# A change to a kernel

A Trainium2 kernel in raw Bass for eight cores. Each change is traced through the code before it is run; then its result is given, and at the end why.

## The inputs

From the reference program:

~~~python
kernel_name = 'mk_recurrent_d1_jaxref_2048_3093e5'
def setup_inputs(seed: int = 0):
    np.random.seed(seed)
    _w = jnp.asarray
    def _L0_attn_setup():
        import jax, jax.numpy as jnp
        import numpy as np
        D_MODEL = 2048
        N_STATE = 256
        RANK = 64
        LEVELS = int(np.log2(N_STATE))
        B, S = (4, 4096)
        def _apply_butterfly(state, A_factors):
            b, s, n = state.shape
            x = state.reshape((b, s) + (2,) * LEVELS)
            for lvl in range(LEVELS):
                ax = 2 + lvl
                x = jnp.moveaxis(jnp.tensordot(x, A_factors[lvl], axes=[[ax], [0]]), -1, ax)
            return x.reshape(b, s, n)
        key = jax.random.key(seed)
        ks = jax.random.split(key, 7)
        u = jax.random.normal(ks[0], (B, S, D_MODEL), dtype=jnp.float32)
        A_factors = jax.random.normal(ks[1], (LEVELS, 2, 2), dtype=jnp.float32)
        A_factors = A_factors / jnp.linalg.norm(A_factors, axis=-1, keepdims=True)
        W_b_rank = jax.random.normal(ks[2], (D_MODEL, RANK), dtype=jnp.float32) * (1.0 / np.sqrt(D_MODEL))
        W_b_state = jax.random.normal(ks[3], (RANK, N_STATE), dtype=jnp.float32) * (1.0 / np.sqrt(RANK))
        W_c_rank = jax.random.normal(ks[4], (N_STATE, RANK), dtype=jnp.float32) * (1.0 / np.sqrt(N_STATE))
        W_c_model = jax.random.normal(ks[5], (RANK, D_MODEL), dtype=jnp.float32) * (1.0 / np.sqrt(RANK))
        D_vec = jax.random.normal(ks[6], (D_MODEL,), dtype=jnp.float32) * 0.02
        return {'u': u, 'A_factors': A_factors, 'W_b_rank': W_b_rank, 'W_b_state': W_b_state, 'W_c_rank': W_c_rank, 'W_c_model': W_c_model, 'D_vec': D_vec}
    _L0_attn_in = _L0_attn_setup()
    def _L0_ffn_setup():
        import jax, jax.numpy as jnp
        import numpy as np
        QMAX = 127.0
        QMIN = -128.0
        key = jax.random.key(seed)
        k1, k2, k3 = jax.random.split(key, 3)
        B, N, D, O = (4, 4096, 2048, 2048)
        x = jax.random.normal(k1, (B, N, D), dtype=jnp.float32)
        weight = jax.random.normal(k2, (O, D), dtype=jnp.float32)
        bias = jax.random.normal(k3, (O,), dtype=jnp.float32)
        return {'x': x, 'weight': weight, 'bias': bias}
    _L0_ffn_in = _L0_ffn_setup()
    _d = {
        "L0_attn_u": _L0_attn_in["u"],
        "L0_attn_A_factors": _L0_attn_in["A_factors"],
        "L0_attn_W_b_rank": _L0_attn_in["W_b_rank"],
        "L0_attn_W_b_state": _L0_attn_in["W_b_state"],
        "L0_attn_W_c_rank": _L0_attn_in["W_c_rank"],
        "L0_attn_W_c_model": _L0_attn_in["W_c_model"],
        "L0_attn_D_vec": _L0_attn_in["D_vec"],
        "L0_ffn_weight": _L0_ffn_in["weight"],
        "L0_ffn_bias": _L0_ffn_in["bias"],
    }
    _x0 = _d["L0_attn_u"]
    _d["L0_attn_u"] = jax.random.normal(jax.random.fold_in(jax.random.key(seed), 1), (8, 4096, 2048), dtype=_x0.dtype)
    del _x0
    return _d
~~~

## The kernel

This version passes the check below.

~~~python
import numpy as np
import concourse.bass as bass
import concourse.mybir as mybir
from concourse.bass_utils import run_bass_kernel_spmd
from contextlib import ExitStack
F32 = mybir.dt.float32
F16 = mybir.dt.float16
ALU = mybir.AluOpType
AX = mybir.AxisListType
ACT = mybir.ActivationFunctionType
C = 32
NT = 16
D = 2048
EPS = 1e-5
M32 = float(1.5 * 2.0 ** 23)
M16 = 1536.0
NU = 6
NX = 4
SR = 8
NS = 4
NM, VS, QM, PW, RP, XS, A2 = 0, 1, 2, 3, 5, 7, 8
def ring(i, n):
    return 16 * (i // n + 1)
def build():
    nc = bass.Bass("TRN2", target_bir_lowering=False,
                   detect_race_conditions=False)
    u_h = nc.dram_tensor("u", [C * 128, D], F32, kind="ExternalInput").ap()
    A_h = nc.dram_tensor("A", [8, 2, 2], F32, kind="ExternalInput").ap()
    wbr_h = nc.dram_tensor("Wbr", [D, 64], F32, kind="ExternalInput").ap()
    wbs_h = nc.dram_tensor("Wbs", [64, 256], F32, kind="ExternalInput").ap()
    wcr_h = nc.dram_tensor("Wcr", [256, 64], F32, kind="ExternalInput").ap()
    wcm_h = nc.dram_tensor("Wcm", [64, D], F32, kind="ExternalInput").ap()
    dv_h = nc.dram_tensor("Dv", [D], F32, kind="ExternalInput").ap()
    wff_h = nc.dram_tensor("Wff", [D, D], F32, kind="ExternalInput").ap()
    bias_h = nc.dram_tensor("bias", [D], F32, kind="ExternalInput").ap()
    out_h = nc.dram_tensor("out", [C * 128, D], F32, kind="ExternalOutput").ap()
    with ExitStack() as es:
        sb = lambda n, s, dt=F32: es.enter_context(nc.sbuf_tensor(n, s, dt))
        pes = ExitStack()
        stg = [pes.enter_context(nc.sbuf_tensor(f"stg{i}", [128, D], F32)) for i in range(NS)]
        wq = pes.enter_context(nc.sbuf_tensor("wq", [128, 2, D], F16))
        pes.close()
        y16 = sb("y16", [128, 2, D], F16)
        zs = sb("zs", [128, 2, D], F16)
        xn = sb("xn", [128, 2, D], F16)
        uB5 = sb("ub5", [128, D])
        uB4 = sb("ub4", [128, D])
        ub = [sb(f"ub{i}", [128, D]) for i in range(4)] + [uB4, uB5]
        wT = sb("wT", [128, NT, D], F16)
        drep = sb("drep", [128, D], F16)
        brep = sb("brep", [128, D], F16)
        q32 = sb("q32", [128, D])
        v16 = sb("v16", [128, 2, D], F16)
        xT = sb("xT", [128, NX, NT, 128], F16)
        wbr16 = sb("wbr16", [128, NT, 64], F16)
        wcm16 = sb("wcm16", [128, D], F16)
        z2sb = sb("z2sb", [128, 2, 128], F16)
        stats = sb("stats", [128, SR, 16])
        wstat = sb("wstat", [128, NT, 4])
        exn = sb("exn", [128, 2])
        cst = sb("cst", [128, 1])
        ones32 = sb("ones32", [128, 128])
        ones16 = sb("ones16", [1, 128], F16)
        ident = sb("ident", [128, 128])
        ident16 = sb("ident16", [128, 128], F16)
        abuf = sb("abuf", [1, 32])
        arep = sb("arep", [64, 32])
        wbsA = sb("wbsA", [64, 256])
        wbsB = sb("wbsB", [64, 256])
        wbsT = sb("wbsT", [128, 2, 64])
        wcrS = sb("wcrS", [128, 2, 64])
        wsmT = sb("wsmT", [64, 128])
        wbrS = sb("wbrS", [128, NT, 64])
        ffnps = es.enter_context(nc.psum_tensor("ffnps", [128, D], F32))
        pps = ExitStack()
        tps = pps.enter_context(nc.psum_tensor("tps", [128, 2, NT, 128], F16))
        pps.close()
        zps = es.enter_context(nc.psum_tensor("zps", [128, D], F32))
        sem = lambda n: es.enter_context(nc.semaphore(n))
        ab_ld = sem("ab_ld")
        sm_ld = sem("sm_ld")
        wbr_ld = sem("wbr_ld")
        wcm_ld = sem("wcm_ld")
        row_ld = sem("row_ld")
        w_ld = [sem(f"w_ld{i}") for i in range(NS)]
        u_ld = [sem(f"u_ld{i}") for i in range(NU)]
        x_tr = [sem(f"x_tr{i}") for i in range(NX)]
        o_st = [sem(f"o_st{i}") for i in range(NU)]
        o_last = sem("o_last")
        d_cst = sem("d_cst")
        d_bf = sem("d_bf")
        d_ws = sem("d_ws")
        d_wd = sem("d_wd")
        d_we = sem("d_we")
        d_qm = sem("d_qm")
        d_sm = sem("d_sm")
        d_v = sem("d_v")
        d_rnd = sem("d_rnd")
        d_t = sem("d_t")
        d_s = sem("d_s")
        d_y = sem("d_y")
        d_sg = sem("d_sg")
        d_out = sem("d_out")
        a_pre = sem("a_pre")
        a_wbr = sem("a_wbr")
        a_wq = sem("a_wq")
        a_we = sem("a_we")
        a_sum = sem("a_sum")
        a_sq = sem("a_sq")
        a_xn = sem("a_xn")
        a_z2 = sem("a_z2")
        a_zs = sem("a_zs")
        a_silu = sem("a_silu")
        p_pre = sem("p_pre")
        p_wt = sem("p_wt")
        p_z2 = sem("p_z2")
        p_z3 = sem("p_z3")
        p_ffn = sem("p_ffn")
        g_iota = sem("g_iota")
        g_pow = sem("g_pow")
        block = es.enter_context(nc.Block())
        st = lambda c, k, n=1: stats[:, c % SR, k:k + n]
        L = C - 1
        PARTS = [(0, 1024), (1024, 1536), (1536, 2048)]
        ycount = lambda c, h: 2 * c + h + 1 if c >= 2 else 2 * h + c + 1
        ybank = lambda c, h: h if c >= 2 else c
        zcount = lambda c, h: 4 * (c // 2) + 2 * h + c % 2 + 1
        @block.sync
        def _(sync):
            def uload(c):
                if c >= NU:
                    sync.wait_ge(o_st[c % NU], ring(c - NU, NU))
                sync.dma_start(out=ub[c % NU][:],
                               in_=u_h[c * 128:(c + 1) * 128, :]).then_inc(u_ld[c % NU], 16)
            def transpose(c):
                sync.wait_ge(d_v, c + 1)
                if c >= NX:
                    sync.wait_ge(p_ffn, ycount(c - NX, 1))
                sync.dma_start_transpose(out=xT[:, c % NX, :, :],
                                         in_=v16[:, c % 2, :]).then_inc(x_tr[c % NX], 16)
            sync.wait_ge(w_ld[0], 16)
            uload(0)
            uload(1)
            sync.dma_start(out=ub[3][0:64, :], in_=wcm_h).then_inc(wcm_ld, 16)
            uload(2)
            transpose(0)
            transpose(1)
            sync.wait_ge(a_pre, 6)
            uload(3)
            sync.wait_ge(a_wq, NT)
            sync.wait_ge(p_wt, NT)
            uload(4)
            uload(5)
            transpose(2)
            transpose(3)
            transpose(4)
            transpose(5)
            uload(6)
            uload(7)
            for a in range(4, C - 2, 2):
                if a + 4 < C:
                    uload(a + 4)
                transpose(a + 2)
                transpose(a + 3)
                if a + 5 < C:
                    uload(a + 5)
            for k, (lo, hi) in enumerate(PARTS):
                sync.wait_ge(d_out, L + k + 1)
                sync.dma_start(out=out_h[L * 128:C * 128, lo:hi],
                               in_=ub[L % NU][:, lo:hi]).then_inc(o_last, 16)
            for i in range(NU - 1):
                sync.wait_ge(o_st[(L - NU + 1 + i) % NU], ring(L - NU + 1 + i, NU))
            sync.wait_ge(o_last, 48)
        @block.scalar
        def _(scalar):
            scalar.preload_act_table(ACT.Silu)
            scalar.dma_start(out=abuf[:], in_=A_h.rearrange("a b c -> (a b c)").rearrange(
                "(a b) -> a b", a=1)).then_inc(ab_ld, 16)
            scalar.dma_start(out=wbsA[:], in_=wbs_h).then_inc(sm_ld, 16)
            scalar.dma_start(out=wcrS[:], in_=wcr_h.rearrange("(j p) n -> p j n", p=128)
                             ).then_inc(sm_ld, 16)
            scalar.dma_start(out=wbrS[:], in_=wbr_h.rearrange("(t p) n -> p t n", p=128)
                             ).then_inc(wbr_ld, 16)
            def evict(done, dst, src):
                scalar.wait_ge(p_pre, done)
                scalar.activation(out=dst, in_=src, func=ACT.Identity).then_inc(a_pre, 1)
            def quant(oc):
                scalar.wait_ge(d_ws, 3 * oc + 3)
                if oc >= 2:
                    scalar.wait_ge(p_wt, oc - 1)
                scalar.activation(out=wq[:, oc % 2, :], in_=stg[oc % NS][:], func=ACT.Identity,
                                  scale=wstat[:, oc, 2:3], bias=cst[:, 0:1]).then_inc(a_wq, 1)
            def wevict(oc):
                scalar.wait_ge(p_wt, oc + 1)
                scalar.activation(out=wT[:, 8:16, oc * 128:(oc + 1) * 128],
                                  in_=tps[:, oc % 2, 8:16, :],
                                  func=ACT.Identity).then_inc(a_we, 1)
            def msum(c):
                scalar.wait_ge(u_ld[c % NU], ring(c, NU))
                if c >= 1:
                    scalar.wait_ge(d_qm, c)
                if c >= SR:
                    scalar.wait_ge(d_y, 2 * (c - SR) + 2)
                scalar.activation(out=q32[:], in_=ub[c % NU][:], func=ACT.Identity,
                                  scale=-1.0 / D, accum_out=st(c, NM)).then_inc(a_sum, 1)
            def msquare(c):
                scalar.wait_ge(a_sum, c + 1)
                scalar.activation(out=q32[:], in_=ub[c % NU][:], func=ACT.Square,
                                  bias=st(c, NM), accum_out=st(c, VS)).then_inc(a_sq, 1)
            def moments(c):
                msum(c)
                msquare(c)
            def xnorm(c):
                scalar.wait_ge(d_v, c + 1)
                if c >= 2:
                    scalar.wait_ge(d_s, c - 1)
                scalar.activation(out=xn[:, c % 2, :], in_=v16[:, c % 2, :], func=ACT.Identity,
                                  scale=st(c, XS)).then_inc(a_xn, 1)
            def z2evict(p):
                scalar.wait_ge(p_z2, 2 * p + 2)
                if p >= 2:
                    scalar.wait_ge(p_z3, 4 * (p - 2) + 4)
                scalar.activation(out=z2sb[:, p % 2, :], in_=zps[:, 0:128] if p else ffnps[:, 1024:1152],
                                  func=ACT.Identity).then_inc(a_z2, 1)
            def zevict(c, h):
                if c >= 2:
                    scalar.wait_ge(d_out, c - 1)
                scalar.wait_ge(p_z3, zcount(c, h))
                scalar.activation(out=zs[:, c % 2, h * 1024:(h + 1) * 1024],
                                  in_=zps[:, (c % 2) * 1024:(c % 2 + 1) * 1024], func=ACT.Identity,
                                  scale=st(c, XS)).then_inc(a_zs, 1)
            def silu(c):
                scalar.wait_ge(d_y, ycount(c, 1))
                scalar.activation(out=y16[:, c % 2, :], in_=y16[:, c % 2, :],
                                  func=ACT.Silu).then_inc(a_silu, 1)
            evict(1, arep[:], ffnps[0:64, 0:32])
            evict(2, drep[:], zps[:])
            evict(3, brep[:], ffnps[:])
            evict(4, wbsT[:], ffnps[:, 0:128].rearrange("p (a b) -> p a b", a=2))
            evict(5, wsmT[:], ffnps[0:64, 512:640])
            scalar.wait_ge(d_cst, 7)
            SUM = {2: 0, 4: 1, 8: 2, 11: 3}
            for oc in range(NT):
                if oc in SUM:
                    msum(SUM[oc])
                if oc - 1 in SUM:
                    msquare(SUM[oc - 1])
                quant(oc)
                if oc >= 1:
                    wevict(oc - 1)
                if oc == 5:
                    evict(6, wcm16[:], ffnps[:])
                if oc == 7:
                    scalar.wait_ge(wbr_ld, 16)
                    scalar.activation(out=wbr16[:], in_=wbrS[:], func=ACT.Identity).then_inc(a_wbr, 1)
                if oc == 10:
                    z2evict(0)
            wevict(NT - 1)
            xnorm(0)
            xnorm(1)
            zevict(0, 0)
            zevict(1, 0)
            moments(4)
            zevict(0, 1)
            zevict(1, 1)
            silu(0)
            z2evict(1)
            xnorm(2)
            moments(5)
            xnorm(3)
            for a in range(2, C, 2):
                zevict(a, 0)
                silu(a - 1)
                if a > 2 and a + 3 < C:
                    moments(a + 3)
                zevict(a + 1, 0)
                if a + 4 < C:
                    moments(a + 4)
                zevict(a, 1)
                silu(a)
                zevict(a + 1, 1)
                if a + 2 < C:
                    xnorm(a + 2)
                    z2evict(a // 2 + 1)
                    xnorm(a + 3)
            for k, (lo, hi) in enumerate(PARTS):
                scalar.wait_ge(d_y, 2 * L + k + 1)
                scalar.activation(out=y16[:, L % 2, lo:hi], in_=y16[:, L % 2, lo:hi],
                                  func=ACT.Silu).then_inc(a_silu, 1)
        @block.vector
        def _(vector):
            vector.memset(exn[:], -0.5).then_inc(d_cst, 1)
            vector.memset(ones32[:], 1.0).then_inc(d_cst, 1)
            vector.memset(ones16[:], 1.0).then_inc(d_cst, 1)
            vector.memset(cst[:, 0:1], M16).then_inc(d_cst, 1)
            vector.wait_ge(g_iota, 1)
            vector.tensor_single_scalar(out=ident[:], in_=ident[:], scalar=0.0,
                                        op=ALU.is_equal).then_inc(d_cst, 1)
            vector.wait_ge(d_cst, 5)
            vector.tensor_copy(out=ident16[:], in_=ident[:]).then_inc(d_cst, 1)
            vector.engine_nop().then_inc(d_cst, 1)
            vector.wait_ge(a_pre, 1)
            vector.wait_ge(sm_ld, 32)
            cur, nxt = wbsA, wbsB
            for lvl in range(8):
                s = 2 ** (7 - lvl)
                vsrc = cur.ap().rearrange("p (nb two s) -> p nb two s", two=2, s=s)
                vdst = nxt.ap().rearrange("p (nb two s) -> p nb two s", two=2, s=s)
                for j in range(2):
                    vector.tensor_scalar(out=vdst[:, :, j, :], in0=vsrc[:, :, 1, :],
                                         scalar1=arep[:, 4 * lvl + 2 + j:4 * lvl + 3 + j],
                                         scalar2=None, op0=ALU.mult).then_inc(d_bf, 1)
                for j in range(2):
                    vector.wait_ge(d_bf, 4 * lvl + 1 + j)
                    vector.scalar_tensor_tensor(out=vdst[:, :, j, :], in0=vsrc[:, :, 0, :],
                                                scalar=arep[:, 4 * lvl + j:4 * lvl + j + 1],
                                                in1=vdst[:, :, j, :], op0=ALU.mult,
                                                op1=ALU.add).then_inc(d_bf, 1)
                vector.wait_ge(d_bf, 4 * lvl + 4)
                cur, nxt = nxt, cur
            def wscale(oc):
                vector.wait_ge(w_ld[oc % NS], ring(oc, NS))
                vector.reduce_max(out=wstat[:, oc, 0:1], in_=stg[oc % NS][:], axis=AX.X,
                                  apply_absolute_value=True).then_inc(d_ws, 1)
                vector.wait_ge(d_ws, 3 * oc + 1)
                vector.tensor_scalar(out=wstat[:, oc, 1:2], in0=wstat[:, oc, 0:1], scalar1=1e-8,
                                     scalar2=1.0 / 127.0, op0=ALU.max,
                                     op1=ALU.mult).then_inc(d_ws, 1)
                vector.wait_ge(d_ws, 3 * oc + 2)
                vector.reciprocal(out=wstat[:, oc, 2:3], in_=wstat[:, oc, 1:2]).then_inc(d_ws, 1)
            def wback(oc):
                vector.wait_ge(a_wq, oc + 1)
                vector.tensor_scalar(out=wq[:, oc % 2, :], in0=wq[:, oc % 2, :], scalar1=M16,
                                     scalar2=wstat[:, oc, 1:2], op0=ALU.subtract,
                                     op1=ALU.mult).then_inc(d_wd, 1)
            def wevict(oc):
                vector.wait_ge(p_wt, oc + 1)
                vector.tensor_copy(out=wT[:, 0:8, oc * 128:(oc + 1) * 128],
                                   in_=tps[:, oc % 2, 0:8, :]).then_inc(d_we, 1)
            def rowmax(c):
                vector.wait_ge(a_sq, c + 1)
                vector.reduce_max(out=st(c, QM), in_=q32[:], axis=AX.X).then_inc(d_qm, 1)
                vector.tensor_scalar(out=st(c, PW), in0=st(c, VS), scalar1=127.0 * 127.0 / D,
                                     scalar2=127.0 * 127.0 * EPS, op0=ALU.mult,
                                     op1=ALU.add).then_inc(d_sm, 1)
                vector.wait_ge(d_qm, c + 1)
                vector.wait_ge(d_sm, 4 * c + 1)
                vector.scalar_tensor_tensor(out=st(c, PW + 1), in0=st(c, PW), scalar=1e-24,
                                            in1=st(c, QM), op0=ALU.mult,
                                            op1=ALU.max).then_inc(d_sm, 1)
            def scaled(c):
                vector.wait_ge(g_pow, c + 1)
                vector.tensor_scalar(out=st(c, XS), in0=st(c, PW + 1), scalar1=st(c, RP + 1),
                                     scalar2=st(c, RP), op0=ALU.mult,
                                     op1=ALU.mult).then_inc(d_sm, 1)
                vector.tensor_scalar(out=st(c, A2), in0=st(c, RP + 1), scalar1=127.0,
                                     scalar2=None, op0=ALU.mult).then_inc(d_sm, 1)
                if c >= 2:
                    vector.wait_ge(x_tr[(c - 2) % NX], ring(c - 2, NX))
                    vector.wait_ge(a_xn, c - 1)
                vector.wait_ge(d_sm, 4 * c + 4)
                vector.tensor_scalar(out=v16[:, c % 2, :], in0=ub[c % NU][:], scalar1=st(c, NM),
                                     scalar2=st(c, A2), op0=ALU.add,
                                     op1=ALU.mult).then_inc(d_v, 1)
            def rnd(c):
                vector.wait_ge(p_z2, 2 * (c // 2) + 2)
                sl = xT[:, c % NX, :, :].rearrange("p a b -> p (a b)")
                vector.tensor_scalar(out=sl, in0=sl, scalar1=M32, scalar2=M32, op0=ALU.add,
                                     op1=ALU.subtract).then_inc(d_rnd, 1)
            def yhalf(c, h):
                b = ybank(c, h)
                vector.wait_ge(p_ffn, ycount(c, h))
                if c == 0:
                    vector.wait_ge(a_wq, NT)
                vector.scalar_tensor_tensor(out=y16[:, c % 2, h * 1024:(h + 1) * 1024],
                                            in0=ffnps[:, b * 1024:(b + 1) * 1024],
                                            scalar=st(c, XS),
                                            in1=brep[:, h * 1024:(h + 1) * 1024],
                                            op0=ALU.mult, op1=ALU.add).then_inc(d_y, 1)
            def dterm(c):
                vector.wait_ge(a_xn, c + 1)
                vector.tensor_mul(out=xn[:, c % 2, :], in0=xn[:, c % 2, :],
                                  in1=drep[:]).then_inc(d_t, 1)
            def ssum(c):
                vector.wait_ge(d_t, c + 1)
                vector.wait_ge(a_zs, zcount(c, 1))
                vector.tensor_add(out=zs[:, c % 2, :], in0=zs[:, c % 2, :],
                                  in1=xn[:, c % 2, :]).then_inc(d_s, 1)
            def gate(c):
                vector.wait_ge(a_silu, c + 1)
                vector.wait_ge(d_s, c + 1)
                vector.tensor_mul(out=zs[:, c % 2, :], in0=zs[:, c % 2, :],
                                  in1=y16[:, c % 2, :]).then_inc(d_sg, 1)
                vector.wait_ge(d_sg, c + 1)
                vector.tensor_add(out=ub[c % NU][:], in0=zs[:, c % 2, :],
                                  in1=ub[c % NU][:]).then_inc(d_out, 1)
            for oc in range(NT):
                wscale(oc)
                if oc >= 1:
                    wback(oc - 1)
                if oc >= 2:
                    wevict(oc - 2)
                if oc == 4:
                    rowmax(0)
                if oc == 5:
                    scaled(0)
                if oc == 6:
                    rowmax(1)
                if oc == 7:
                    scaled(1)
                if oc == 10:
                    rowmax(2)
                if oc == 11:
                    rnd(0)
                    rnd(1)
            wback(NT - 1)
            yhalf(0, 0)
            wevict(NT - 2)
            wevict(NT - 1)
            yhalf(1, 0)
            scaled(2)
            rowmax(3)
            dterm(0)
            dterm(1)
            scaled(3)
            yhalf(0, 1)
            rowmax(4)
            ssum(0)
            ssum(1)
            rnd(2)
            rnd(3)
            scaled(4)
            yhalf(1, 1)
            rowmax(5)
            gate(0)
            scaled(5)
            for a in range(2, C, 2):
                b = a + 1
                if a > 2:
                    yhalf(a - 1, 1)
                    if a + 2 < C:
                        scaled(a + 2)
                gate(a - 1)
                yhalf(a, 0)
                if a > 2 and b + 2 < C:
                    rowmax(b + 2)
                dterm(a)
                if a > 2 and b + 2 < C:
                    scaled(b + 2)
                yhalf(a, 1)
                ssum(a)
                dterm(b)
                gate(a)
                yhalf(b, 0)
                if a + 2 < C:
                    rnd(a + 2)
                    rnd(b + 2)
                ssum(b)
                if a + 4 < C:
                    rowmax(a + 4)
            for k, (lo, hi) in enumerate(PARTS):
                if k >= 1:
                    vector.wait_ge(p_ffn, 2 * L + k + 1)
                    vector.scalar_tensor_tensor(out=y16[:, L % 2, lo:hi], in0=ffnps[:, lo:hi],
                                                scalar=st(L, XS), in1=brep[:, lo:hi],
                                                op0=ALU.mult, op1=ALU.add).then_inc(d_y, 1)
                vector.wait_ge(a_silu, L + k + 1)
                vector.wait_ge(d_s, C)
                vector.tensor_mul(out=zs[:, L % 2, lo:hi], in0=zs[:, L % 2, lo:hi],
                                  in1=y16[:, L % 2, lo:hi]).then_inc(d_sg, 1)
                vector.wait_ge(d_sg, L + k + 1)
                vector.tensor_add(out=ub[L % NU][:, lo:hi], in0=zs[:, L % 2, lo:hi],
                                  in1=ub[L % NU][:, lo:hi]).then_inc(d_out, 1)
        @block.tensor
        def _(tensor):
            tensor.wait_ge(ab_ld, 16)
            tensor.wait_ge(d_cst, 7)
            tensor.matmul(ffnps[0:64, 0:32], ones32[0:1, 0:64], abuf[:],
                          start=True, stop=True).then_inc(p_pre, 1)
            tensor.wait_ge(row_ld, 32)
            for og in range(4):
                mm = tensor.matmul(zps[:, og * 512:(og + 1) * 512], ones16[:],
                                   drep[0:1, og * 512:(og + 1) * 512], start=True, stop=True)
                if og == 3:
                    mm.then_inc(p_pre, 1)
            tensor.wait_ge(a_pre, 1)
            for og in range(4):
                mm = tensor.matmul(ffnps[:, og * 512:(og + 1) * 512], ones16[:],
                                   brep[0:1, og * 512:(og + 1) * 512], start=True, stop=True)
                if og == 3:
                    mm.then_inc(p_pre, 1)
            tensor.wait_ge(d_bf, 32)
            tensor.wait_ge(a_pre, 3)
            tensor.transpose(ffnps[0:128, 0:64], wbsA[:, 0:128], ident[0:64, 0:64])
            tensor.transpose(ffnps[0:128, 64:128], wbsA[:, 128:256],
                             ident[0:64, 0:64]).then_inc(p_pre, 1)
            tensor.wait_ge(a_pre, 4)
            for k in range(2):
                col = 512 + 64 * k
                tensor.matmul(ffnps[0:64, col:col + 64], wcrS[:, 0, :], wbsT[:, 0, :],
                              start=True, stop=False)
                mm = tensor.matmul(ffnps[0:64, col:col + 64], wcrS[:, 1, :], wbsT[:, 1, :],
                                   start=False, stop=True)
                if k == 1:
                    mm.then_inc(p_pre, 1)
            def wtile(oc):
                tensor.wait_ge(d_wd, oc + 1)
                if oc >= 2:
                    tensor.wait_ge(d_we, oc - 1)
                    tensor.wait_ge(a_we, oc - 1)
                for t in range(NT):
                    mm = tensor.transpose(tps[:, oc % 2, t, :], wq[:, oc % 2, t * 128:(t + 1) * 128],
                                          ident16[:])
                    if t == NT - 1:
                        mm.then_inc(p_wt, 1)
            def z2(p):
                for c in (2 * p, 2 * p + 1):
                    tensor.wait_ge(x_tr[c % NX], ring(c, NX))
                if p >= 1:
                    tensor.wait_ge(a_zs, 4 * (p - 1) + 4)
                for t in range(NT):
                    for k in range(2):
                        h = 64 * k
                        mm = tensor.matmul(zps[h:h + 64, 0:128] if p else ffnps[h:h + 64, 1024:1152],
                                           wbr16[:, t, :], xT[:, (2 * p + k) % NX, t, :],
                                           start=(t == 0), stop=(t == NT - 1))
                        if t == NT - 1:
                            mm.then_inc(p_z2, 1)
            def z3(p, h):
                if h == 0:
                    tensor.wait_ge(a_z2, p + 1)
                    if p >= 1:
                        tensor.wait_ge(a_zs, 4 * (p - 1) + 4)
                else:
                    tensor.wait_ge(a_zs, 4 * p + 2)
                for j in range(2):
                    og = 2 * h + j
                    for k in range(2):
                        r = 64 * k
                        mm = tensor.matmul(zps[:, (2 * k + j) * 512:(2 * k + j + 1) * 512],
                                           z2sb[r:r + 64, p % 2, :],
                                           wcm16[r:r + 64, og * 512:(og + 1) * 512],
                                           start=True, stop=True)
                        if j == 1:
                            mm.then_inc(p_z3, 1)
            def ffn(c, h, t0=0, t1=NT):
                if t0 == 0:
                    tensor.wait_ge(d_rnd, c + 1)
                    if c >= 2:
                        tensor.wait_ge(d_y, ycount(c - 1, h) if c >= 3 else h + 3)
                    elif h == 1:
                        tensor.wait_ge(d_y, c + 1)
                b = ybank(c, h)
                for t in range(t0, t1):
                    for k in range(2):
                        mm = tensor.matmul(ffnps[:, (2 * b + k) * 512:(2 * b + k + 1) * 512],
                                           xT[:, c % NX, t, :],
                                           wT[:, t, (2 * h + k) * 512:(2 * h + k + 1) * 512],
                                           start=(t == 0), stop=(t == NT - 1))
                        if t == NT - 1 and k == 1:
                            mm.then_inc(p_ffn, 1)
            wtile(0)
            wtile(1)
            wtile(2)
            tensor.wait_ge(a_pre, 5)
            tensor.wait_ge(wcm_ld, 16)
            for og in range(4):
                mm = tensor.matmul(ffnps[:, og * 512:(og + 1) * 512], wsmT[:],
                                   ub[3][0:64, og * 512:(og + 1) * 512], start=True, stop=True)
                if og == 3:
                    mm.then_inc(p_pre, 1)
            for oc in range(3, 10):
                wtile(oc)
            tensor.wait_ge(a_wbr, 1)
            tensor.wait_ge(a_pre, 6)
            z2(0)
            wtile(10)
            tensor.wait_ge(d_we, 8)
            tensor.wait_ge(a_we, 8)
            ffn(0, 0, 0, 5)
            wtile(11)
            ffn(0, 0, 5, 11)
            wtile(12)
            ffn(0, 0, 11, 16)
            wtile(13)
            tensor.wait_ge(a_z2, 1)
            ffn(1, 0, 0, 5)
            wtile(14)
            ffn(1, 0, 5, 10)
            wtile(15)
            ffn(1, 0, 10, 16)
            tensor.wait_ge(d_we, NT)
            tensor.wait_ge(a_we, NT)
            z3(0, 0)
            ffn(0, 1)
            z3(0, 1)
            ffn(1, 1, 0, 8)
            z2(1)
            ffn(1, 1, 8, 16)
            for p in range(1, C // 2):
                a, b = 2 * p, 2 * p + 1
                z3(p, 0)
                ffn(a, 0)
                ffn(a, 1)
                z3(p, 1)
                ffn(b, 0)
                if b + 1 < C:
                    z2(p + 1)
                    ffn(b, 1)
            tensor.wait_ge(d_y, 2 * (L - 1) + 2)
            for og in (2, 3):
                for t in range(NT):
                    mm = tensor.matmul(ffnps[:, og * 512:(og + 1) * 512], xT[:, L % NX, t, :],
                                       wT[:, t, og * 512:(og + 1) * 512],
                                       start=(t == 0), stop=(t == NT - 1))
                    if t == NT - 1:
                        mm.then_inc(p_ffn, 1)
        @block.gpsimd
        def _(gpsimd):
            gpsimd.iota(ident[:], pattern=[[1, 128]], base=0, channel_multiplier=-1,
                        allow_small_or_imprecise_dtypes=True).then_inc(g_iota, 1)
            def wload(oc):
                if oc >= NS:
                    gpsimd.wait_ge(a_wq, oc - NS + 1)
                gpsimd.dma_start(out=stg[oc % NS][:],
                                 in_=wff_h[oc * 128:(oc + 1) * 128, :]).then_inc(w_ld[oc % NS], 16)
            gpsimd.dma_start(out=drep[0:1, :], in_=dv_h.rearrange("(a b) -> a b", a=1)
                             ).then_inc(row_ld, 16)
            gpsimd.dma_start(out=brep[0:1, :], in_=bias_h.rearrange("(a b) -> a b", a=1)
                             ).then_inc(row_ld, 16)
            gpsimd.wait_ge(sm_ld, 32)
            wload(0)
            wload(1)
            wload(2)
            wload(3)
            def power(c):
                gpsimd.wait_ge(d_sm, 4 * c + 2)
                gpsimd.tensor_tensor(out=st(c, RP, 2), in0=st(c, PW, 2), in1=exn[:],
                                     op=ALU.pow).then_inc(g_pow, 1)
            def store(c):
                gpsimd.wait_ge(d_out, c + 1)
                gpsimd.dma_start(out=out_h[c * 128:(c + 1) * 128, :],
                                 in_=ub[c % NU][:]).then_inc(o_st[c % NU], 16)
            gpsimd.wait_ge(d_cst, 7)
            for oc in range(NS, NT):
                wload(oc)
                if oc == 7:
                    power(0)
                if oc == 9:
                    power(1)
                if oc == 14:
                    power(2)
            power(3)
            power(4)
            power(5)
            store(0)
            for a in range(2, C, 2):
                store(a - 1)
                if a > 2 and a + 3 < C:
                    power(a + 3)
                store(a)
                if a + 4 < C:
                    power(a + 4)
    return nc
_CACHED = None
def _get_nc():
    global _CACHED
    if _CACHED is None:
        _CACHED = build()
    return _CACHED
def kernel(L0_attn_u, L0_attn_A_factors, L0_attn_W_b_rank, L0_attn_W_b_state,
           L0_attn_W_c_rank, L0_attn_W_c_model, L0_attn_D_vec, L0_ffn_weight,
           L0_ffn_bias):
    nc = _get_nc()
    f = lambda a: np.ascontiguousarray(np.asarray(a), dtype=np.float32)
    base = {
        "A": f(L0_attn_A_factors), "Wbr": f(L0_attn_W_b_rank),
        "Wbs": f(L0_attn_W_b_state), "Wcr": f(L0_attn_W_c_rank),
        "Wcm": f(L0_attn_W_c_model), "Dv": f(L0_attn_D_vec),
        "Wff": f(L0_ffn_weight), "bias": f(L0_ffn_bias),
    }
    u = f(L0_attn_u)
    in_maps = [dict(base, u=np.ascontiguousarray(u[i])) for i in range(8)]
    res = run_bass_kernel_spmd(nc, in_maps, core_ids=list(range(8)))
    return np.stack([np.asarray(res.results[i]["out"], dtype=np.float32)
                     for i in range(8)], axis=0)
~~~

## The check

Each version is built for the chip and then run in the instruction-level simulator with its race detector on. The run must end, and the outputs must be finite and agree with the reference within bounds. A version can fail by a data race, a semaphore race, a deadlock, NaN or inf, wrong values, a read of memory that it has not written, or a refusal by the build. The simulator fills memory that was never written with NaN and refuses most reads of bytes that still belong to an earlier tile.

## Change 1, to the kernel above

~~~diff
--- before.py
+++ after.py
@@ -93,7 +93,8 @@
         d_wd = sem("d_wd")
         d_we = sem("d_we")
         d_qm = sem("d_qm")
-        d_sm = sem("d_sm")
+        d_pw = sem("d_pw")
+        d_sc = sem("d_sc")
         d_v = sem("d_v")
         d_rnd = sem("d_rnd")
         d_t = sem("d_t")
@@ -150,9 +151,9 @@
             sync.wait_ge(a_wq, NT)
             sync.wait_ge(p_wt, NT)
             uload(4)
-            uload(5)
             transpose(2)
             transpose(3)
+            uload(5)
             transpose(4)
             transpose(5)
             uload(6)
@@ -267,10 +268,12 @@
             z2evict(1)
             xnorm(2)
             moments(5)
+            silu(1)
             xnorm(3)
             for a in range(2, C, 2):
                 zevict(a, 0)
-                silu(a - 1)
+                if a > 2:
+                    silu(a - 1)
                 if a > 2 and a + 3 < C:
                     moments(a + 3)
                 zevict(a + 1, 0)
@@ -342,23 +345,23 @@
                 vector.reduce_max(out=st(c, QM), in_=q32[:], axis=AX.X).then_inc(d_qm, 1)
                 vector.tensor_scalar(out=st(c, PW), in0=st(c, VS), scalar1=127.0 * 127.0 / D,
                                      scalar2=127.0 * 127.0 * EPS, op0=ALU.mult,
-                                     op1=ALU.add).then_inc(d_sm, 1)
+                                     op1=ALU.add).then_inc(d_pw, 1)
                 vector.wait_ge(d_qm, c + 1)
-                vector.wait_ge(d_sm, 4 * c + 1)
+                vector.wait_ge(d_pw, 2 * c + 1)
                 vector.scalar_tensor_tensor(out=st(c, PW + 1), in0=st(c, PW), scalar=1e-24,
                                             in1=st(c, QM), op0=ALU.mult,
-                                            op1=ALU.max).then_inc(d_sm, 1)
+                                            op1=ALU.max).then_inc(d_pw, 1)
             def scaled(c):
                 vector.wait_ge(g_pow, c + 1)
                 vector.tensor_scalar(out=st(c, XS), in0=st(c, PW + 1), scalar1=st(c, RP + 1),
                                      scalar2=st(c, RP), op0=ALU.mult,
-                                     op1=ALU.mult).then_inc(d_sm, 1)
+                                     op1=ALU.mult).then_inc(d_sc, 1)
                 vector.tensor_scalar(out=st(c, A2), in0=st(c, RP + 1), scalar1=127.0,
-                                     scalar2=None, op0=ALU.mult).then_inc(d_sm, 1)
+                                     scalar2=None, op0=ALU.mult).then_inc(d_sc, 1)
                 if c >= 2:
                     vector.wait_ge(x_tr[(c - 2) % NX], ring(c - 2, NX))
                     vector.wait_ge(a_xn, c - 1)
-                vector.wait_ge(d_sm, 4 * c + 4)
+                vector.wait_ge(d_sc, 2 * c + 2)
                 vector.tensor_scalar(out=v16[:, c % 2, :], in0=ub[c % NU][:], scalar1=st(c, NM),
                                      scalar2=st(c, A2), op0=ALU.add,
                                      op1=ALU.mult).then_inc(d_v, 1)
@@ -417,12 +420,12 @@
             yhalf(0, 0)
             wevict(NT - 2)
             wevict(NT - 1)
+            rowmax(3)
+            scaled(2)
             yhalf(1, 0)
-            scaled(2)
-            rowmax(3)
+            scaled(3)
             dterm(0)
             dterm(1)
-            scaled(3)
             yhalf(0, 1)
             rowmax(4)
             ssum(0)
@@ -431,8 +434,9 @@
             rnd(3)
             scaled(4)
             yhalf(1, 1)
+            gate(0)
             rowmax(5)
-            gate(0)
+            gate(1)
             scaled(5)
             for a in range(2, C, 2):
                 b = a + 1
@@ -440,7 +444,7 @@
                     yhalf(a - 1, 1)
                     if a + 2 < C:
                         scaled(a + 2)
-                gate(a - 1)
+                    gate(a - 1)
                 yhalf(a, 0)
                 if a > 2 and b + 2 < C:
                     rowmax(b + 2)
@@ -634,7 +638,7 @@
             wload(2)
             wload(3)
             def power(c):
-                gpsimd.wait_ge(d_sm, 4 * c + 2)
+                gpsimd.wait_ge(d_pw, 2 * c + 2)
                 gpsimd.tensor_tensor(out=st(c, RP, 2), in0=st(c, PW, 2), in1=exn[:],
                                      op=ALU.pow).then_inc(g_pow, 1)
             def store(c):
~~~

### Trace

1. The hunks in order.
   - (a) `d_sm` is replaced by two semaphores, `d_pw` and `d_sc`.
   - (b) Sync: `uload(5)` (buffer `uB5`, semaphore `u_ld[5]`) moves from before `transpose(2)` to after `transpose(3)`.
   - (c) Scalar: `silu(1)` (`y16[:, 1]`, `a_silu`) moves from the `a == 2` trip to between `moments(5)` and `xnorm(3)`. The loop call is guarded by `if a > 2`.
   - (d) `rowmax` counts on `d_pw`, two per chunk; `scaled` counts on `d_sc`, two per chunk.
   - (e) Vector: `rowmax(3)` and `scaled(2)` now precede `yhalf(1, 0)`, and `scaled(3)` precedes `dterm(0)`.
   - (f) Vector: `gate(0)` goes before `rowmax(5)`, and `gate(1)` goes after it and before `scaled(5)`.
   - (g) Vector loop: `gate(a - 1)` is indented under `if a > 2`.
   - (h) GpSimd: `power` waits on `d_pw` at `2 * c + 2`.

2. Is any use of `d_sm` left? Its users were `rowmax`, `scaled` and `power`, and all three are rewritten. The semaphore count rises by one to roughly 65, below the 256 that the Trainium skill gives per core, of which some are reserved.

3. Counts on `d_pw`. `rowmax(0)` raises it to 1, waits for 1, then raises it to 2; `power(0)` waits for 2. `rowmax(3)` makes 7 and 8, and `power(3)` waits for 8. `rowmax(31)` makes 63 and 64, and `power(31)` waits for 64. The calls come in order 0, 1, 2, 3, 4, 5; in the loop, `a=4` calls `rowmax(7)` then `rowmax(8)`, and `rowmax(6)` ends the trip `a=2`. The order is ascending, so each value belongs to its chunk.

4. Counts on `d_sc`. `scaled(c)` adds two, then waits for `2 * c + 2`: 2 for chunk 0, 12 for chunk 5, 64 for chunk 31. The order is 0 to 5, then `scaled(6)` and `scaled(7)` at `a=4`. That wait still covers `st(c, XS)` and `st(c, A2)` before `v16` is computed, and `d_v` still publishes `XS` to `xnorm`.

5. Can a different increment satisfy `power(2)`'s wait for 6, now that `rowmax(3)` may run before `scaled(2)`? The seventh increment comes from the same Vector queue, which the Trainium skill describes as strict FIFO. A wait for 6 needs six increments; the first five are covered by the wait `d_pw >= 5` inside `rowmax(2)`, and the sixth is its `scalar_tensor_tensor`. Between that instruction and `rowmax(3)`, Vector runs many held waits, such as `a_wq` at 16 and `p_wt` at 16. Those follow later Vector instructions on the same queue (`d_wd` feeds `p_wt`), so the sixth increment is in before the seventh starts. The bytes differ too: `power(2)` reads stats slot 2, and `rowmax(3)` writes slot 3.

6. Later pairs: `rowmax(4)` comes after `scaled(3)`, which waited for `g_pow >= 4`, itself after `power(3)`. `rowmax(5)` follows `scaled(4)`. In the loop, at `a=4`, `scaled(6)` precedes `rowmax(7)`, `scaled(7)` precedes `rowmax(8)`. So only the pair of chunks 2 and 3 overlaps, and step 5 orders it.

7. Does the new Vector prologue stall for ever? `rowmax(3)` waits `a_sq >= 4`. `msum(3)` is at `oc == 11` and needs `d_qm >= 3` from `rowmax(2)` at Vector `oc == 10`; `msquare(3)` is at `oc == 12`. Both precede. `scaled(2)` waits `g_pow >= 3`; `power(2)` runs after `wload(14)`, which needs only `a_wq >= 11`. It also waits `x_tr[0] >= 16` from `transpose(0)` and `a_xn >= 1` from `xnorm(0)`. Scalar reaches `xnorm(0)` after its `wevict(15)`, which waits for `p_wt` 16; `wtile(15)` needs `d_wd` 16 and 14 each from `d_we` and `a_we`, all issued earlier. No Vector instruction after `scaled(2)` is needed.

8. `yhalf(1, 0)` waits `p_ffn >= 2`; `ffn(1, 0)` needs `d_rnd >= 2` and `a_z2 >= 1`, both from the weight loop. `scaled(3)` needs `g_pow >= 4` (`rowmax(3)` is already issued, and `power(3)` follows `wload(15)`), `x_tr[1]` and `a_xn >= 2` from `xnorm(1)`, which `dterm(1)` needed anyway. `v16` slots 0 and 1 are therefore overwritten only after both readers finish.

9. Does the later `uload(5)` close a cycle? `transpose(2)` and `transpose(3)` need `d_v` 3 and 4, from `scaled(2)` and `scaled(3)`. Steps 7 and 8 show that neither depends on `u_ld[5]`. The first consumer is `moments(5)`, with `wait_ge(u_ld[5], 16)`.

10. Bytes under `uB5`. After `pes.close()`, `y16`, `zs`, `xn`, `uB5`, `uB4` take 8 KiB each over `stg0`, `stg1`, `stg2`, `stg3`, `wq`. `uload(5)` thus overwrites `stg3`. It still follows `sync.wait_ge(a_wq, NT)`, after the last `quant` read and, through `d_ws`, the Vector read. Closed.

11. Scalar from `moments(4)`: `msum(4)` waits `d_qm >= 4`, met by `rowmax(3)`. `zevict(0, 1)` and `zevict(1, 1)` need `z3(0, 1)`; `silu(0)` needs `d_y` 3; `z2evict(1)` needs `p_z2` 4, from transposes 2 and 3 plus `a_zs` 4. `xnorm(2)` needs `d_v` 3 and `d_s` 1. `moments(5)` needs `d_qm` 5 from `rowmax(4)`.

12. `silu(1)` waits `d_y >= 4`, the count of `yhalf(1, 1)`. Vector before that point needs `ssum(1)` (`a_zs` 4), `rnd(2)`, `rnd(3)` (`p_z2` 4), `scaled(4)` (`a_xn` 3 from `xnorm(2)`, `g_pow` 5) and `p_ffn` 4. None lies after `silu(1)` on Scalar. On the way back, `gate(0)` needs `a_silu` 1, `rowmax(5)` needs `a_sq` 6 from before `silu(1)`, and `gate(1)` needs `a_silu` 2. `scaled(5)` needs `a_xn` 4; `xnorm(3)` follows `silu(1)` and needs `d_v` 4 and `d_s` 2. The two queues interleave without a cycle.

13. Loop counts. For `a=2` both `silu(1)` and `gate(1)` are skipped, having run once already. The `gate(a - 1)` line sits outside the inner `if a + 2 < C`, so at `a=30` `gate(29)` still runs. `a_silu` and `d_out` keep chunk order, so `store` counts and the tail's `L + k + 1` hold.

14. Reuse after the early `gate(1)`: it writes `zs[:, 1]` and `ub[1]`. `zevict(3, 0)` waits `d_out >= 2`; `store(1)` waits the same; `uload(7)` waits `o_st[1]`. The next `y16[:, 1]` writer, `yhalf(3, 0)`, comes after `gate(1)`'s own `d_sg` wait on Vector, so its read of `y16` has finished.

15. PSUM: no Tensor wait or bank changes. The `d_y` order 1 to 4 is still (0,0), (1,0), (0,1), (1,1), so `ffn(2, 0)` at 3 and `ffn(2, 1)` at 4 hold. New operands: none.

16. Weighing: no fault was met. The riskiest access is the early `scaled(2)` overwriting `v16[:, 0]`, closed by `vector.wait_ge(a_xn, c - 1)` with the `x_tr` wait. The next is `power(2)` beside `rowmax(3)`, closed by `gpsimd.wait_ge(d_pw, 2 * c + 2)`. The version should pass.

Verdict before the run: it passes the check (chance of passing: 93 in 100).

### Result

The version passed the check.

## Why change 1 passed

A near version deadlocked:

~~~text
DeadlockException: Deadlock detected!
simulate(): machine quiescent with 5 timeline(s) still parked — deadlock:
  Core 0: DVE waits for an instruction of its own.
  Core 0: DVE is stuck at I-1160 (EventSemaphore, just before kernel.py:350): d_sm (Sem132) is 11 and must be >= 13. DVE I-1161 (TensorScalarPtr, kernel.py:350) would add 1, but comes 1 instruction after this wait, on the same engine; 116 more instructions would add to it.
[cut]
~~~

From that version to this one:

~~~diff
--- before.py
+++ after.py
@@ -94,5 +94,6 @@
         d_we = sem("d_we")
         d_qm = sem("d_qm")
-        d_sm = sem("d_sm")
+        d_pw = sem("d_pw")
+        d_sc = sem("d_sc")
         d_v = sem("d_v")
         d_rnd = sem("d_rnd")
@@ -345,21 +346,21 @@
                 vector.tensor_scalar(out=st(c, PW), in0=st(c, VS), scalar1=127.0 * 127.0 / D,
                                      scalar2=127.0 * 127.0 * EPS, op0=ALU.mult,
-                                     op1=ALU.add).then_inc(d_sm, 1)
+                                     op1=ALU.add).then_inc(d_pw, 1)
                 vector.wait_ge(d_qm, c + 1)
-                vector.wait_ge(d_sm, 4 * c + 1)
+                vector.wait_ge(d_pw, 2 * c + 1)
                 vector.scalar_tensor_tensor(out=st(c, PW + 1), in0=st(c, PW), scalar=1e-24,
                                             in1=st(c, QM), op0=ALU.mult,
-                                            op1=ALU.max).then_inc(d_sm, 1)
+                                            op1=ALU.max).then_inc(d_pw, 1)
             def scaled(c):
                 vector.wait_ge(g_pow, c + 1)
                 vector.tensor_scalar(out=st(c, XS), in0=st(c, PW + 1), scalar1=st(c, RP + 1),
                                      scalar2=st(c, RP), op0=ALU.mult,
-                                     op1=ALU.mult).then_inc(d_sm, 1)
+                                     op1=ALU.mult).then_inc(d_sc, 1)
                 vector.tensor_scalar(out=st(c, A2), in0=st(c, RP + 1), scalar1=127.0,
-                                     scalar2=None, op0=ALU.mult).then_inc(d_sm, 1)
+                                     scalar2=None, op0=ALU.mult).then_inc(d_sc, 1)
                 if c >= 2:
                     vector.wait_ge(x_tr[(c - 2) % NX], ring(c - 2, NX))
                     vector.wait_ge(a_xn, c - 1)
-                vector.wait_ge(d_sm, 4 * c + 4)
+                vector.wait_ge(d_sc, 2 * c + 2)
                 vector.tensor_scalar(out=v16[:, c % 2, :], in0=ub[c % NU][:], scalar1=st(c, NM),
                                      scalar2=st(c, A2), op0=ALU.add,
@@ -638,5 +639,5 @@
             wload(3)
             def power(c):
-                gpsimd.wait_ge(d_sm, 4 * c + 2)
+                gpsimd.wait_ge(d_pw, 2 * c + 2)
                 gpsimd.tensor_tensor(out=st(c, RP, 2), in0=st(c, PW, 2), in1=exn[:],
                                      op=ALU.pow).then_inc(g_pow, 1)
~~~

The change issues `rowmax(3)` before `scaled(2)` on Vector. This is the only pair where a later chunk's `rowmax` precedes an earlier chunk's `scaled`, and so the only place where a count that assumes chunk order can break.

`vector.wait_ge(d_pw, 2 * c + 1)` keeps it right. `d_pw` counts `rowmax` increments alone: three chunks give 6, the `tensor_scalar` of `rowmax(3)`, its second instruction, makes 7, and the wait asks 7. `scaled` counts apart, on `d_sc`.

The near version kept one `d_sm`. Chunks 0 and 1 give 8, `rowmax(2)` makes 10, and the first increment of `rowmax(3)` makes 11. `vector.wait_ge(d_sm, 4 * c + 1)` asks 13. The missing two belong to `scaled(2)`, which stands later on the same queue. The message says exactly this: "is 11 and must be >= 13", with DVE waiting for an instruction of its own. Its 1 plus 116 remaining increments and the 11 make 128, which is 4 for each of 32 chunks.

In the starting kernel, `scaled(2)` stood before `rowmax(3)`, so `d_sm` read 12 and then 13. The deciding rule comes from code and message: an engine cannot pass a wait whose missing increments lie behind it on its own queue.

The trace in hindsight. The forecast was right. Step 3 decided it: `rowmax(3)` makes 7 and 8 on `d_pw`, so its own wait for 7 needs nothing from `scaled(2)`. Step 6 correctly singled out chunks 2 and 3. The trace did not say that the old shared count would hang under this order.

Step 2 is false at "roughly 65": the printed list has 57 semaphores before the change and 58 after it.

Step 16 ranks the `v16` overwrite first, while the near version's run broke at the counter. Its waits do close the `v16` access. The pass settles the queue cycles examined in steps 7 to 9, 11 and 12 in the simulator; no chip run is shown. No step rested on left-out lines.

To carry over. When calls that share one cumulative semaphore are reordered on an engine, recount each wait from the increments issued before it in the new order. A threshold that includes a later call's increments deadlocks that engine, and separate counters for the two call types remove that dependence.
